# A change to a kernel

A Trainium2 kernel in raw Bass. Each change is traced through the code before it is run; then its result is given, and at the end why.

## The inputs

From the reference program:

~~~python
kernel_name = 'mk_conv_preact_d2_conv_nchw192_r2_2d288c'
~~~

The reference program's inputs, by name, type and shape:

~~~text
x: float32 [8, 96, 96, 96]
L0_conv_w_h: float32 [96, 1, 1, 7]
L0_conv_w_v: float32 [96, 1, 7, 1]
L0_conv_w_d45: float32 [96, 1, 7, 7]
L0_conv_w_d135: float32 [96, 1, 7, 7]
L0_conv_w_att1: float32 [48, 384]
L0_conv_w_att2: float32 [384, 48]
L0_conv_w_proj: float32 [96, 96, 3, 3]
L1_conv_temperature: float32 [1, 4, 1, 1]
L1_conv_w_qkv: float32 [288, 96]
L1_conv_w_proj: float32 [96, 96]
L1_conv_w_kv: float32 [192, 96]
L1_conv_w_q1: float32 [96, 96]
L1_conv_w_q2: float32 [96, 96]
L1_conv_w_kvconv: float32 [192, 1, 3, 3]
L1_conv_w_projf: float32 [96, 96]
~~~

## The kernel

This version passes the check below. Parts that the changes do not touch are left out, as marked.

~~~python
from contextlib import ExitStack
import concourse.bass as bass
from concourse import mybir
F32 = mybir.dt.float32
F32R = mybir.dt.float32r
ALU = mybir.AluOpType
ACT = mybir.ActivationFunctionType
AX = mybir.AxisListType
B, C, H, W = 8, 96, 96, 96
N = H * W
HEADS, HD = 4, 24
MID = 48
DIRS, KT = 4, 7
PAD = KT // 2
CR = 16
NCH = H // CR
XR, XP = CR + 2 * PAD, W + 2 * PAD
GR = 8
NG = H // GR
TR = 4
EP = W + 1
EN = (H + 2) * EP + 2
NV = W // 2 + 1
BANK = 512
SLOTS = 5
RES = 3
STATS = N // BANK
XSTAT = CR * W // BANK
U_MAX = 2 * STATS
U_ROWS = H // TR
U_DFT = C // 4 + C // 8
U_KV = H // 2
U_E = H // TR
AT_ROWS = U_MAX
AT_DFT1 = AT_ROWS + U_ROWS
AT_KV = AT_DFT1 + U_DFT
AT_DFT2 = AT_KV + U_KV
AT_E = AT_DFT2 + U_DFT
USES = AT_E + U_E
DFT_ORDER = []
for _j in range(C // 8 + 1):
    if _j < C // 8:
        DFT_ORDER += [(1, 2 * _j), (1, 2 * _j + 1)]
    if _j >= 1:
        DFT_ORDER.append((2, _j - 1))
assert len(DFT_ORDER) == U_DFT
CENTRE_FIRST = (4, 0, 1, 2, 3, 5, 6, 7, 8)
CENTRE_LAST = CENTRE_FIRST[::-1]
PADS = 6
TAPS = DIRS * (KT - 1)
UNITS = 2 * NCH
LEAD = 8
LEAD_TAPS = 6
MAX_TAPS = 4
UNIT_USES, UNIT_1 = 19, AT_DFT1 + 8
assert UNIT_1 + (LEAD - 3) * UNIT_USES + 16 < AT_E
GN_AT = 8
SUMS_AFTER = (0, 1, 1, 2, 1, 1)
HID_AT = 9
EDGES = 2
XN = STATS
ETILES = 3
VROWS, BEHIND = 4, 3
L0_SMALL, L1_SMALL, GN_SMALL = 8, 21, 7
def unit(u):
    return u // 2, NCH - 1 - u // 2, (u % 2 * 2, u % 2 * 2 + 1)
def first_image(b):
    return isinstance(b, int) and b == 0
def taps_before(b):
    return 0 if first_image(b) else b * (NCH * TAPS) - NCH * (KT - 1)
def unit_taps(b, u, k, parity):
    if first_image(b) and u % 2:
        return taps_before(b) + u // 2 * (TAPS - (KT - 1)) + TAPS // 2 + k
    per_turn = TAPS - (KT - 1) if first_image(b) else TAPS
    return taps_before(b) + u // 2 * per_turn + u % 2 * (TAPS // 2) + 2 * (k - 1) + parity + 1
def firsts_before(b, q):
    return q * (DIRS - 1) if first_image(b) else b * (DIRS * NCH) - NCH + q * DIRS
def tap_shift(d, k):
    s = k - PAD
    return [(0, s), (s, 0), (s, s), (s, -s)][d]
def build(nc, a, out):
    with ExitStack() as ctx:
        def sb(name, shape, dt=F32):
            return ctx.enter_context(nc.sbuf_tensor(name, shape, dt))
        def sem(name):
            return ctx.enter_context(nc.semaphore(name))
        EBYTES = -(-EN * 4 // 32) * 32
        arena = sb("arena", [128, 2 * EBYTES // 4])
        lo0 = nc.sbuf_base - 2 * EBYTES
        e_hi = nc.alloc_sbuf_tensor_at("e_hi", [C, EN], F32R, offset=lo0)
        e_lo = nc.alloc_sbuf_tensor_at("e_lo", [C, EN], F32R, offset=lo0 + EBYTES)
        z = nc.alloc_sbuf_tensor_at("z", [W, H, C], F32, offset=lo0)
        t_sp = nc.alloc_sbuf_tensor_at("t_sp", [H, NV, 2 * C], F32, offset=lo0 + H * C * 4)
        assert (H * C + NV * 2 * C) * 4 <= 2 * EBYTES
        SBYTES = CR * W * 4
        arena2 = sb("arena2", [128, SBYTES // 4])
        s0 = nc.sbuf_base - SBYTES
        s1 = nc.alloc_sbuf_tensor_at("s1", [H, 2, 8, W], F32, offset=s0)
        a32 = nc.alloc_sbuf_tensor_at("a32", [C, 9, C], F32, offset=s0)
        acc = nc.alloc_sbuf_tensor_at("acc", [C, CR, W], F32, offset=s0)
        x1 = sb("x1", [C + 1, N])
        xin = sb("xin", [C, 2, XR, XP])
        feat = sb("feat", [C, DIRS, CR * W])
# ... lines 104 to 117 left out
        att1, att2 = sb("att1", [C, DIRS, MID]), sb("att2", [MID, DIRS * C])
        xstats, x1stats = sb("xstats", [C, STATS, 6]), sb("x1stats", [C, 2 * NG, 6])
        mv, gstat, gpar = sb("mv", [C, 2]), sb("gstat", [C, 2]), sb("gpar", [C, 4])
        xpar, x1par = sb("xpar", [C, 2]), sb("x1par", [C, 2])
# ... lines 122 to 133 left out
        banks = ctx.enter_context(nc.psum_tensor("banks", [128, 8, BANK], F32))
# ... lines 135 to 137 left out
        feats_d = nc.dram_tensor("feats_d", (DIRS, C, N), F32, kind="Internal").ap()
# ... lines 139 to 174 left out
        def wait(eng, s, value):
            if not isinstance(value, int) or value > 0:
                eng.wait_ge(s, value)
        def apart(eng):
            eng.sem_inc(waits_passed[eng.engine], 1)
        def rows(buf, r0, n, dx=0):
            at = (r0 + 1) * EP + 1 + dx
            return buf[:, at:at + n * EP].rearrange("p (r c) -> p r c", c=EP)[:, :, 0:W]
        def small_chain(eng, s, total, i):
            state = [0]
            def step(ins):
                state[0] += 1
                assert state[0] <= total
                ins.then_inc(s, 1)
                eng.wait_ge(s, i * total + state[0])
            return step
        def stat_slot(n):
            return (n + NCH) % DIRS
        nstat = [len([n for n in range(NCH) if stat_slot(n) == s]) for s in range(DIRS)]
        per_slot = [nstat[s] + NCH - 1 for s in range(DIRS)]
        def stat_loaded(b, n):
            s = stat_slot(n)
            return feat_loaded[s], (b * per_slot[s] + n // DIRS + 1) * 16
        def summed(ch, k):
            return (ch + k) % DIRS
        def slot_free(b, ch, k):
            return (b * NCH + ch - 1) * DIRS + min(k + 2, DIRS)
        def combo_loaded(b, ch, d):
            return feat_loaded[d], (b * per_slot[d] + nstat[d] + ch) * 16
        def res_loads(b, j):
            return res_loaded[j % RES], (b * (NG // RES) + j // RES + 1) * 16
        def image(t, i):
            return t[i] if isinstance(i, int) else t[bass.ds(i, 1)].rearrange("a c n -> (a c) n")
        def steps(eng, start, step):
            start(0)
            step(0, True, False, True)
            with eng.Fori(1, B - 1) as b:
                step(b, True, True, True)
            step(B - 1, True, True, False)
            step(B, False, True, False)
        @block.sync
        def _(sp):
# ... lines 217 to 221 left out
            def load_xin(b, q):
                ch = NCH - 1 - q
                lo, hi = max(0, ch * CR - PAD), min(H, ch * CR + CR + PAD)
                at = lo - (ch * CR - PAD)
                x = image(a["x"], b)
                if q >= 2:
                    wait(sp, tap_done, unit_taps(b, 2 * q - 3, KT - 1, 0 if first_image(b) else 1))
                else:
                    last_turn = TAPS - (KT - 1) if isinstance(b, int) and b == 1 else TAPS
                    wait(sp, tap_done, 0 if first_image(b) else taps_before(b) + (q - 1) * last_turn)
                if first_image(b) and q >= 2:
                    sp.wait_ge(last_dir_sums, 2 * (q - 1))
                apart(sp)
                if isinstance(b, int) and b == 1:
                    sp.wait_ge(last_dir_sums, 2 * NCH)
                if isinstance(b, int) and b == 0 and q < 2:
                    sp.wait_ge(zeroed, 1)
                sp.dma_start(xin[:, q % 2, at:at + hi - lo, PAD:PAD + W],
                             x[:, lo * W:hi * W].rearrange("c (r w) -> c r w", w=W)).then_inc(xin_loaded[q % 2], 16)
            def start(b):
                x = image(a["x"], b)
                for n in range(NCH):
                    s = stat_slot(n)
                    if n < DIRS:
                        wait(sp, combo, slot_free(b, 0, n))
                    else:
                        wait(sp, x_stat, b * STATS + (n - DIRS + 1) * XSTAT)
                    sp.dma_start(feat[:, s], x[:, n * CR * W:(n + 1) * CR * W]).then_inc(feat_loaded[s], 16)
                    if first_image(b) and n == 1:
                        for dst, src in loads:
                            sp.dma_start(dst, src).then_inc(w_loaded, 16)
                load_xin(b, 0)
                load_xin(b, 1)
            def step(b, first, second, more):
                if not first:
                    return
                for u in range(UNITS - 2):
                    q, ch, dirs = unit(u)
                    for d in dirs:
                        if first_image(b) and d == DIRS - 1:
                            sp.wait_ge(last_dir_made, 2 * (q + 1))
                        else:
                            wait(sp, tap_done, unit_taps(b, u, KT - 1, d % 2))
                        sp.dma_start(feats_d[d, :, ch * CR * W:(ch + 1) * CR * W], feat[:, d]).then_inc(feat_stored[d], 16)
                    if u % 2 and q + 2 < NCH:
                        load_xin(b, q + 2)
                for ch in range(1, NCH):
                    for k in range(DIRS):
                        d = summed(ch, k)
                        if ch == 1:
                            wait(sp, feat_stored[d], (b + 1) * (NCH - 1) * 16)
                            apart(sp)
                        wait(sp, combo, slot_free(b, ch, k))
                        sp.dma_start(feat[:, d], feats_d[d, :, ch * CR * W:(ch + 1) * CR * W]).then_inc(feat_loaded[d], 16)
                if more:
                    start(b + 1)
            steps(sp, start, step)
        @block.gpsimd
        def _(pool):
            def gn_pow(chain, per, i, at, col, done):
                wait(pool, chain, i * per + at)
                pool.tensor_tensor(gpar[:, col:col + 1], gpar[:, col:col + 1], consts[:, 0:1], ALU.pow).then_inc(done, 1)
            def zero_pads():
                for e in (e_hi, e_lo):
                    f = e[:, :].bitcast(F32)
                    pool.memset(f[:, 0:EP], 0.0).then_inc(pads_zero, 1)
                    pool.memset(f[:, (H + 1) * EP:EN], 0.0).then_inc(pads_zero, 1)
                    pool.memset(f[:, EP:EP + H * EP].rearrange("p (r c) -> p r c", c=EP)[:, :, 0:1], 0.0)\
                        .then_inc(pads_zero, 1)
            def start(b):
                gn_pow(gnx_small, GN_SMALL, b, 5, 0, gnx_pow)
            def step(b, first, second, more):
                if second:
                    i = b - 1
                    pool.wait_ge(gram_done, i + 1)
                    apart(pool)
                    zero_pads()
                    pool.wait_ge(l1_small, i * L1_SMALL + 5)
                    pool.tensor_tensor(l1v[:, 1:2], l1v[:, 0:1], consts[:, 1:2], ALU.pow).then_inc(l1_pow, 1)
                    o = image(out, i)
                    for j in range(NG):
                        pool.wait_ge(fin_copied, i * NG + j + 1)
                        if j == 0:
                            apart(pool)
                            pool.wait_ge(x1_stored, (i + 1) * NG * 16)
                        apart(pool)
                        pool.dma_start(o[:, j * GR * W:(j + 1) * GR * W], res[:, j % RES], accum_op=ALU.add)\
                            .then_inc(out_stored[j % RES], 16)
                if first:
                    if not second:
                        zero_pads()
                    x, o = image(a["x"], b), image(out, b)
                    for j in range(NG + 1):
                        if j < NG:
                            if j < RES:
                                wait(pool, out_stored[j], b * (NG // RES) * 16)
                            else:
                                wait(pool, x1_done, b * NG + j - RES + 1)
                            apart(pool)
                            pool.dma_start(res[:, j % RES], x[:, j * GR * W:(j + 1) * GR * W])\
                                .then_inc(res_loaded[j % RES], 16)
                        if j >= 1:
                            pool.wait_ge(x1_done, b * NG + j)
                            apart(pool)
                            pool.dma_start(o[:, (j - 1) * GR * W:j * GR * W], x1[0:C, (j - 1) * GR * W:j * GR * W])\
                                .then_inc(x1_stored, 16)
                        if more and j == GN_AT:
                            start(b + 1)
                    gn_pow(gnx1_small, GN_SMALL, b, 5, 2, gnx1_pow)
# ... lines 331 to 338 left out
            for s in range(RES):
                pool.wait_ge(out_stored[s], B * (NG // RES) * 16)
        @block.scalar
        def _(act):
            wp32 = a32
            beside = [None]
            first_w = [wh[:, 0:1], wv[:, 0:1], w45[:, 0:1], w135[:, KT - 1:KT]]
            act.wait_ge(w_loaded, 24 * 16)
# ... lines 347 to 352 left out
            def norm_chunk(b, q):
                ch = NCH - 1 - q
                lo, hi = max(0, ch * CR - PAD), min(H, ch * CR + CR + PAD)
                at = lo - (ch * CR - PAD)
                if q == 0:
                    act.wait_ge(gnx_small, b * GN_SMALL + GN_SMALL)
                act.wait_ge(xin_loaded[q % 2], (b * (NCH // 2) + q // 2 + 1) * 16)
                v = xin[:, q % 2, at:at + hi - lo, PAD:PAD + W]
                act.activation(v, v, ACT.Identity, scale=xpar[:, 0:1], bias=xpar[:, 1:2]).then_inc(xin_ready, 1)
            def first_tap(b, u, d):
                q, ch, dirs = unit(u)
                d = dirs[d]
                dy, dx = tap_shift(d, 0)
                by_pe = first_image(b) and d == DIRS - 1
                act.wait_ge(xin_ready, b * NCH + q + 1)
                if q == NCH - 1:
                    act.wait_ge(edge_zero, (b + 1) * EDGES)
                if q >= 1:
                    act.wait_ge(squared, b * DIRS * NCH + (q - 1) * DIRS + d + 1)
                    act.wait_ge(feat_stored[d], (b * (NCH - 1) + q) * 16)
                if by_pe:
                    for half in range(2):
                        act.wait_ge(last_dir_sums, 2 * q + half + 1)
                        act.activation(feat[:, d].rearrange("p (s h n) -> p s h n", s=2, h=2)[:, half],
                                       conv_ps[0:C, half, :, 0:TR * W], ACT.Identity).then_inc(last_dir_made, 1)
                    return
                act.activation(feat[:, d].rearrange("p (r c) -> p r c", c=W),
                               xin[:, q % 2, PAD + dy:PAD + dy + CR, PAD + dx:PAD + dx + W],
                               ACT.Identity, scale=first_w[d]).then_inc(tap_first, 1)
            def square(b, u, d):
                q, ch, dirs = unit(u)
                d = dirs[d]
                if first_image(b) and d == DIRS - 1:
                    act.wait_ge(last_dir_made, 2 * (q + 1))
                else:
                    act.wait_ge(tap_done, unit_taps(b, u, KT - 1, d % 2))
                wait(act, squared, b * DIRS * NCH + q * DIRS + d)
                act.activation(sqjunk[:], feat[:, d], ACT.Square, accum_out=sq[:, d, ch:ch + 1]).then_inc(squared, 1)
            def unit_work(b, u, part=None):
                work = [(square, u, 0), (square, u, 1)]
                if u in (2, 4, 6, 8):
                    work.append((norm_chunk, u // 2 + 1))
                if u + 2 < UNITS:
                    work += [(first_tap, u + 2, 0), (first_tap, u + 2, 1)]
                for f, *args in work if part is None else work[part:part + 1]:
                    f(b, *args)
            def stage(i, u):
                n, after = divmod(u - UNIT_1, UNIT_USES)
                if beside[0] is not None and 0 <= n < LEAD - 2 and after % 4 == 0:
                    unit_work(beside[0], n + 1, after // 4)
                act.wait_ge(stage_full, i * USES + u + 1)
                return stage_ps[:, u % SLOTS]
            def max_row(i):
                act.wait_ge(l1_ps, i * 5 + 1)
                act.activation(wkv[C:C + 1, 0:C], small_ps[0:1, 0:C], ACT.Identity).then_inc(maxrow_ready, 1)
            def u_rows(i):
                for g in range(U_ROWS):
                    ps = stage(i, AT_ROWS + g)
                    act.activation(z[:, g * TR:(g + 1) * TR, :], ps[0:W, 0:TR * C].rearrange("p (r c) -> p r c", c=C),
                                   ACT.Identity).then_inc(stage_evac, 1)
            def dft(i, at, ch0, func):
                for n, (kind, g) in enumerate(DFT_ORDER):
                    ps = stage(i, at + n)
                    if kind == 1:
                        act.activation(s1[:, (g // 2) % 2, (g % 2) * 4:(g % 2) * 4 + 4, :],
                                       ps[0:H, 0:4 * W].rearrange("p (c v) -> p c v", v=W), ACT.Identity).then_inc(stage_evac, 1)
                    else:
                        act.activation(t_sp[:, :, ch0 + 8 * g:ch0 + 8 * g + 8].rearrange("p v c -> p c v"),
                                       ps[0:H, 0:8 * NV].rearrange("p (c v) -> p c v", v=NV), func).then_inc(stage_evac, 1)
            def kv_rows(i):
                for g in range(U_KV):
                    ps = stage(i, AT_KV + g)[0:W, 0:4 * C].rearrange("p (r c) -> p r c", c=2 * C)
                    act.activation(z[:, 2 * g:2 * g + 2, :], ps[:, :, 0:C], ACT.Exp)
                    act.activation(vrow[:, g % VROWS], ps[:, :, C:2 * C], ACT.Identity).then_inc(stage_evac, 1)
            def e_tiles(i, t0, t1):
                for t in range(t0, t1):
                    ps = stage(i, AT_E + t)
                    if t == 0:
                        act.wait_ge(pads_zero, (i + 2) * PADS)
                    if t >= ETILES:
                        act.wait_ge(e_ready, i * U_E + t - ETILES + 1)
                    act.activation(etile[:, t % ETILES], ps[0:C, 0:TR * W], ACT.Exp, bias=nmax[:, 1:2],
                                   accum_out=zq[:, t:t + 1]).then_inc(stage_evac, 1)
            def final_copy(i, j):
                act.wait_ge(fin_ready, i * NG + j + 1)
                if j >= RES:
                    act.wait_ge(out_stored[j % RES], (i * (NG // RES) + j // RES) * 16)
                act.activation(res[:, j % RES].rearrange("p (h n) -> p h n", h=2), conv_ps[0:C, j % 2, :, 0:TR * W],
                               ACT.Identity).then_inc(fin_copied, 1)
            def attn_exp(i):
                act.wait_ge(l1_small, i * L1_SMALL + 13)
                act.activation(junk[:], gram0[:, 0:C], ACT.Exp, bias=l1v[:, 5:6], accum_out=l1v[:, 6:7]).then_inc(l1_exp, 1)
            def a_split(i):
                act.wait_ge(l1_small, i * L1_SMALL + 20)
                act.activation(a_hi[:], a32[:], ACT.Identity).then_inc(a_hi_ready, 1)
            def att_softmax(b):
                act.wait_ge(l0_small, b * L0_SMALL + 6)
                act.activation(l0v[:, 12:16], l0v[:, 4:8], ACT.Exp, bias=l0v[:, 16:17], accum_out=l0v[:, 17:18]).then_inc(l0_exp, 1)
            def fg_high(b, ch):
                act.wait_ge(combo, (b * NCH + ch + 1) * DIRS)
                act.activation(rows(e_hi, ch * CR, CR), acc[:], ACT.Identity).then_inc(fg_hi, 1)
            def xn(b):
                act.wait_ge(gnx1_small, b * GN_SMALL + GN_SMALL)
                act.wait_ge(x1_stored, (b + 1) * NG * 16)
                for p in range(XN):
                    v = x1[0:C, p * (N // XN):(p + 1) * (N // XN)]
                    act.activation(v, v, ACT.Identity, scale=x1par[:, 0:1], bias=x1par[:, 1:2]).then_inc(xn_ready, 1)
            def start(b):
                norm_chunk(b, 0)
                norm_chunk(b, 1)
                for u in range(2):
                    first_tap(b, u, 0)
                    first_tap(b, u, 1)
            def step(b, first, second, more):
                i = b - 1
                beside[0] = b if first and second else None
                if first:
                    unit_work(b, 0)
                    if not second:
                        for u in range(1, LEAD - 1):
                            unit_work(b, u)
                if second:
                    u_rows(i)
                    max_row(i)
                    dft(i, AT_DFT1, 0, ACT.Gelu)
                    kv_rows(i)
                    dft(i, AT_DFT2, C, ACT.Identity)
                    e_tiles(i, 0, 9)
                    attn_exp(i)
                    e_tiles(i, 9, U_E)
                    a_split(i)
                def copies(j0, j1):
                    if second:
                        for j in range(j0, j1):
                            final_copy(i, j)
                if first:
                    unit_work(b, LEAD - 1)
                copies(0, 2)
                if first:
                    unit_work(b, 8)
                copies(2, 5)
                if first:
                    unit_work(b, 9)
                copies(5, 7)
                if first:
                    unit_work(b, 10)
                copies(7, 9)
                if first:
                    unit_work(b, 11)
                copies(9, HID_AT + 1)
                if first:
                    att_softmax(b)
                copies(HID_AT + 1, HID_AT + 2)
                if first:
                    fg_high(b, 0)
                copies(HID_AT + 2, NG)
                if first:
                    for ch in range(1, NCH):
                        fg_high(b, ch)
                    if more:
                        start(b + 1)
                    xn(b)
            steps(act, start, step)
        @block.vector
        def _(dve):
            taps_w = [lambda k: wh[:, k:k + 1], lambda k: wv[:, k:k + 1],
                      lambda k: w45[:, k * KT + k:k * KT + k + 1],
                      lambda k: w135[:, k * KT + KT - 1 - k:k * KT + KT - k]]
            def set_up():
                dve.wait_ge(w_loaded, 24 * 16)
                dve.wait_ge(zeroed, 1)
                dve.wait_ge(consts_set, 5)
                dve.wait_ge(wp_hi_ready, 1)
                dve.tensor_tensor(wp_lo[:], a32[:], wp_hi[:].bitcast(F32), ALU.subtract).then_inc(wp_ready, 1)
            def x_stats(b, n0, n1):
                for n in range(n0, n1):
                    ch, k = n // XSTAT, n % XSTAT
                    if k == 0:
                        s, v = stat_loaded(b, ch)
                        dve.wait_ge(s, v)
                    dve.bn_stats(xstats[:, n, :], feat[:, stat_slot(ch), k * BANK:(k + 1) * BANK]).then_inc(x_stat, 1)
            def group_norm(b, stats, chain, ps_sem, pow_sem, col, par, last_stat, last_count):
                st = small_chain(dve, chain, GN_SMALL, b)
                dve.wait_ge(last_stat, last_count)
                apart(dve)
                st(dve.bn_aggr(mv[:], stats[:]))
                st(dve.scalar_tensor_tensor(out=mv[:, 1:2], in0=mv[:, 0:1], scalar=mv[:, 0:1], in1=mv[:, 1:2],
                                            op0=ALU.mult, op1=ALU.add))
                dve.wait_ge(ps_sem, b + 1)
                st(dve.tensor_copy(gstat[:], small_ps[0:C, 500:502]))
                st(dve.tensor_scalar(gpar[:, 3:4], gstat[:, 0:1], gstat[:, 0:1], None, ALU.mult))
                st(dve.scalar_tensor_tensor(out=gpar[:, col:col + 1], in0=gstat[:, 1:2], scalar=1e-5, in1=gpar[:, 3:4],
                                            op0=ALU.add, op1=ALU.subtract))
                dve.wait_ge(pow_sem, b + 1)
                st(dve.tensor_copy(par[:, 0:1], gpar[:, col:col + 1]))
                st(dve.scalar_tensor_tensor(out=par[:, 1:2], in0=gstat[:, 0:1], scalar=-1.0, in1=par[:, 0:1],
                                            op0=ALU.mult, op1=ALU.mult))
            def edge_rows(b, q):
                at = XR - PAD if q == 0 else 0
                dve.memset(xin[:, q % 2, at:at + PAD, :], 0.0).then_inc(edge_zero, 1)
                dve.wait_ge(edge_zero, b * EDGES + (1 if q == 0 else 2))
            def taps(b, u, n0=0, n1=TAPS // 2, hooks=()):
                q, ch, dirs = unit(u)
                if first_image(b):
                    dirs = [d for d in dirs if d < DIRS - 1]
                for n in range(n0, min(n1, len(dirs) * (KT - 1))):
                    k, d = n // len(dirs) + 1, dirs[n % len(dirs)]
                    dy, dx = tap_shift(d, k)
                    src = xin[:, q % 2, PAD + dy:PAD + dy + CR, PAD + dx:PAD + dx + W]
                    dst = feat[:, d].rearrange("p (r c) -> p r c", c=W)
                    if k == 1:
                        dve.wait_ge(tap_first, firsts_before(b, q) + d + 1)
                    else:
                        dve.wait_ge(tap_done, unit_taps(b, u, k - 1, d % 2))
                    dve.scalar_tensor_tensor(out=dst, in0=src, scalar=taps_w[d](k), in1=dst,
                                             op0=ALU.mult, op1=ALU.add).then_inc(tap_done, 1)
                    for at, hook in hooks:
                        if at == n + 1:
                            hook()
            def maxes(i, n0, n1):
                for n in range(n0, n1):
                    dve.wait_ge(stage_full, i * USES + n + 1)
                    dve.tensor_reduce(mx[:, n % 2, n // 2:n // 2 + 1], stage_ps[0:C, n % SLOTS, :], AX.X, ALU.max)\
                        .then_inc(max_part, 1)
            def e_split(i, t0, t1):
                for t in range(t0, t1):
                    dve.wait_ge(stage_evac, i * (USES - U_MAX) + AT_E - U_MAX + t + 1)
                    dve.tensor_copy(rows(e_hi, t * TR, TR), etile[:, t % ETILES].rearrange("p (r c) -> p r c", c=W))\
                        .then_inc(e_hi_ready, 1)
                    if t >= 1:
                        e_low(i, t - 1)
            def e_low(i, t):
                dve.wait_ge(e_hi_ready, i * U_E + t + 1)
                dve.tensor_tensor(rows(e_lo, t * TR, TR), etile[:, t % ETILES].rearrange("p (r c) -> p r c", c=W),
                                  rows(e_hi, t * TR, TR).bitcast(F32), ALU.subtract).then_inc(e_ready, 1)
            def attention_weights(i, chain):
# ... lines 589 to 598 left out
                st(dve.reciprocal(l1v[:, 2:3], small_ps[0:C, 2 * C:2 * C + 1]))
                st(dve.tensor_scalar(s_t[:], small_ps[0:C, C:2 * C], l1v[:, 2:3], None, ALU.mult))
                st(dve.tensor_copy(m_b[:], ctx_ps[0:C, 128:128 + C]))
                dve.wait_ge(l1_pow, i + 1)
                st(dve.tensor_scalar(l1v[:, 3:4], l1v[:, 1:2], 1e-12, None, ALU.max))
                st(dve.reciprocal(l1v[:, 4:5], l1v[:, 3:4]))
                st(dve.tensor_scalar(l1v[:, 7:8], l1v[:, 4:5], temp[:, 0:1], 1.0 / N, ALU.mult, ALU.mult))
# ... lines 606 to 612 left out
                st(dve.reciprocal(l1v[:, 8:9], l1v[:, 6:7]))
                st(dve.tensor_scalar(att_f[:], junk[:], l1v[:, 8:9], None, ALU.mult))
                e_split(i, 11, 18)
                dve.wait_ge(l1_ps, i * 5 + 4)
                st(dve.tensor_tensor(bk[:], small_ps[0:C, None, 0:C].broadcast_to([C, 9, C]),
                                     wk3[:, :, None].broadcast_to([C, 9, C]), ALU.mult))
                e_split(i, 18, U_E - 1)
                dve.wait_ge(stage_evac, (i + 1) * (USES - U_MAX))
# ... lines 621 to 624 left out
                st(dve.tensor_scalar(a32[:].rearrange("p t c -> p (t c)").rearrange("p (s n) -> p s n", s=2),
                                     a_ps[0:C, :, 0:9 * C // 2], l1v[:, 11:12], None, ALU.mult))
                e_split(i, U_E - 1, U_E)
                dve.wait_ge(a_hi_ready, i + 1)
                st(dve.tensor_tensor(a_lo[:], a32[:], a_hi[:].bitcast(F32), ALU.subtract))
                e_low(i, U_E - 1)
            def x1_sum(b, j):
                s, n = j % RES, res_loads(b, j)
                dve.wait_ge(conv_ready, b * NG + j + 1)
                dve.wait_ge(*n)
                dst = x1[0:C, j * GR * W:(j + 1) * GR * W].rearrange("p (h n) -> p h n", h=2)
                dve.tensor_tensor(dst, conv_ps[0:C, j % 2, :, 0:TR * W], res[:, s].rearrange("p (h n) -> p h n", h=2),
                                  ALU.add).then_inc(x1_done, 1)
                dve.wait_ge(x1_done, b * NG + j + 1)
                for k in range(2):
                    dve.bn_stats(x1stats[:, 2 * j + k, :], dst[:, k, :]).then_inc(x1_stat, 1)
            def attention(b):
                st = small_chain(dve, l0_small, L0_SMALL, b)
                dve.wait_ge(squared, (b + 1) * DIRS * NCH)
                st(dve.tensor_reduce(l0v[:, 8:12], sq[:], AX.X, ALU.add))
                st(dve.tensor_scalar(l0v[:, 0:4], l0v[:, 8:12], 1.0 / N, None, ALU.mult))
                dve.wait_ge(l0_ps, 2 * b + 1)
                st(dve.tensor_copy(hid[:, 0:1], small_ps[0:MID, 504:505]))
                st(dve.scalar_tensor_tensor(out=hid[:, 1:2], in0=hid[:, 0:1], scalar=0.2, in1=hid[:, 0:1],
                                            op0=ALU.mult, op1=ALU.max))
                dve.wait_ge(l0_ps, 2 * b + 2)
                st(dve.tensor_copy(l0v[:, 4:8], small_ps[0:C, 506:510]))
                st(dve.tensor_reduce(l0v[:, 16:17], l0v[:, 4:8], AX.X, ALU.max, negate=True))
                dve.wait_ge(l0_exp, b + 1)
                st(dve.reciprocal(l0v[:, 18:19], l0v[:, 17:18]))
                st(dve.tensor_scalar(l0v[:, 8:12], l0v[:, 12:16], l0v[:, 18:19], None, ALU.mult))
            def products(b, ch, k0, k1, second):
                flat = acc[:].rearrange("p r c -> p (r c)")
                part = feat[:, summed(ch, 0)]
                for k in range(k0, k1):
                    d = summed(ch, k)
                    if ch >= 1:
                        dve.wait_ge(*combo_loaded(b, ch, d))
                    if k == 0:
                        ins = dve.tensor_scalar(part, part, l0v[:, 8 + d:9 + d], None, ALU.mult)
                    else:
                        dve.wait_ge(combo, (b * NCH + ch) * DIRS + k)
                        if k == DIRS - 1:
                            if ch >= 1:
                                dve.wait_ge(fg_ready, b * NCH + ch)
                            if second:
                                dve.wait_ge(fin_ready, (b - 1) * NG + min(NG, 2 * ch + 3))
                            elif ch == 0:
                                dve.wait_ge(pads_zero, PADS)
                        ins = dve.scalar_tensor_tensor(out=flat if k == DIRS - 1 else part, in0=feat[:, d],
                                                       scalar=l0v[:, 8 + d:9 + d], in1=part, op0=ALU.mult, op1=ALU.add)
                    ins.then_inc(combo, 1)
            def fg_low(b, ch):
                dve.wait_ge(fg_hi, b * NCH + ch + 1)
                dve.tensor_tensor(rows(e_lo, ch * CR, CR), acc[:], rows(e_hi, ch * CR, CR).bitcast(F32),
                                  ALU.subtract).then_inc(fg_ready, 1)
            def start(b, between=lambda: None):
                for n in range(STATS):
                    x_stats(b, n, n + 1)
                    if n % (2 * XSTAT) == 2 * XSTAT - 1 and n + 1 < STATS:
                        between()
                if first_image(b):
                    set_up()
                group_norm(b, xstats, gnx_small, gnx_ps, gnx_pow, 0, xpar, x_stat, (b + 1) * STATS)
                between()
                edge_rows(b, 0)
                taps(b, 0, hooks=[(5, between), (9, between)])
            def step(b, first, second, more):
                i = b - 1
                if second:
                    chain = small_chain(dve, l1_small, L1_SMALL, i)
                    for n in range(MAX_TAPS + 1):
                        maxes(i, n * U_MAX // (MAX_TAPS + 1), (n + 1) * U_MAX // (MAX_TAPS + 1))
                        if first and n < MAX_TAPS:
                            taps(b, 1, n, n + 1)
                    dve.wait_ge(max_part, (i + 1) * U_MAX)
                    chain(dve.tensor_reduce(nmax[:], mx[:], AX.X, ALU.max, negate=True))
                if first:
                    taps(b, 1, MAX_TAPS if second else 0)
                    for u in range(2, LEAD):
                        taps(b, u)
                    dve.wait_ge(tap_done, unit_taps(b, LEAD - 1, KT - 1, 0 if first_image(b) else 1))
                    if first_image(b):
                        dve.wait_ge(last_dir_sums, LEAD)
                    edge_rows(b, NCH - 1)
                    taps(b, LEAD, 0, LEAD_TAPS)
                if second:
                    attention_weights(i, chain)
                if first:
                    taps(b, LEAD, LEAD_TAPS)
                    for u in range(LEAD + 1, UNITS):
                        taps(b, u)
                    attention(b)
                    done = [0]
                    def sums():
                        if done[0] < NG:
                            x1_sum(b, done[0])
                            done[0] += 1
                    products(b, 0, 0, 1, second)
                    for ch in range(NCH):
                        products(b, ch, 1, DIRS, second)
                        if ch + 1 < NCH:
                            products(b, ch + 1, 0, 1, second)
                        fg_low(b, ch)
                        for _ in range(SUMS_AFTER[ch]):
                            sums()
                    if more:
                        start(b + 1, sums)
                    while done[0] < NG:
                        sums()
                    group_norm(b, x1stats, gnx1_small, gnx1_ps, gnx1_pow, 2, x1par, x1_stat, (b + 1) * 2 * NG)
            steps(dve, start, step)
        @block.tensor
        def _(pe):
            pe.wait_ge(w_loaded, 24 * 16)
            pe.matmul(small_ps[0:C, 0:C], m_b[:], s_t[:], start=True, stop=True).then_inc(wc_ready, 1)
            pe.wait_ge(wc_copied, 1)
            pe.wait_ge(consts_set, 5)
            def stage(i, u):
                v = u - SLOTS
                if v < 0:
                    pass
                elif v < U_MAX:
                    pe.wait_ge(max_part, i * U_MAX + v + 1)
                else:
                    pe.wait_ge(stage_evac, i * (USES - U_MAX) + v - U_MAX + 1)
                return stage_ps[:, u % SLOTS]
            def evacuated(i, u):
                pe.wait_ge(stage_evac, i * (USES - U_MAX) + u - U_MAX + 1)
            def group_sums(b, chain, done):
                pe.wait_ge(chain, b * GN_SMALL + 2)
                pe.matmul(small_ps[0:C, 500:502], group, mv[:], start=True, stop=True).then_inc(done, 1)
            def conv(i, whi, wlo, done, ready, between={}, low_ready=lambda: None):
                for j in range(NG):
                    ready(j)
                    for h in range(2):
                        if (j, h) in between:
                            between[j, h]()
                        r0 = j * GR + h * TR
                        def tap(t):
                            dy, dx = t // 3 - 1, t % 3 - 1
                            a0, a1 = max(r0, -dy), min(r0 + TR, H - dy)
                            return conv_ps[0:C, j % 2, h, (a0 - r0) * W:(a1 - r0) * W], a0 + dy, a1 - a0, dx
                        for t in CENTRE_FIRST:
# ... lines 769 to 777 left out
            def maxes(i):
                for n in range(U_MAX):
                    t = n // 2
                    pe.wait_ge(xn_ready, i * XN + t + 1)
                    ps = stage(i, n)
                    w = wkv[0:C, 0:C] if n % 2 == 0 else wq
                    pe.matmul(ps[0:C, :], w, x1[0:C, t * BANK:(t + 1) * BANK], start=True, stop=True)\
                        .then_inc(stage_full, 1)
            def dft(i, at):
                for n, (kind, g) in enumerate(DFT_ORDER):
                    ps = stage(i, at + n)
                    if kind == 1:
                        if g == 0:
                            evacuated(i, at - 1)
                        for c in range(4):
                            last = pe.matmul(ps[0:H, c * W:(c + 1) * W], z[:, :, 4 * g + c], w_dft, start=(c == 0), stop=(c == 3),
                                             skip_group_check=True)
                    else:
                        first_of = [k for k, v in enumerate(DFT_ORDER) if v == (1, 2 * g + 1)][0]
                        evacuated(i, at + first_of)
                        d = ps[0:H, 0:8 * NV].rearrange("p (c v) -> p c v", v=NV)
                        pe.matmul(d, dcos, s1[:, g % 2, :, 0:NV], start=True, stop=False)
                        last = pe.matmul(d[:, :, 1:NV - 1], dnsin, s1[:, g % 2, :, NV:W], start=False, stop=True)
                    last.then_inc(stage_full, 1)
            def ctx_rows(i, g):
                evacuated(i, AT_KV + g)
                for r in range(2):
                    last = pe.matmul(ctx_ps[0:C, 0:C], vrow[:, g % VROWS, r, :], z[:, 2 * g + r, :],
                                     start=(g == 0 and r == 0), stop=(g == U_KV - 1 and r == 1))
                return last
            def q_tiles(i, t0, t1):
                for t in range(t0, t1):
                    ps = stage(i, AT_E + t)
                    pe.matmul(ps[0:C, 0:TR * W], wq, x1[0:C, t * TR * W:(t + 1) * TR * W], start=True, stop=True)\
                        .then_inc(stage_full, 1)
            def attention_block(i, between):
                maxes(i)
                for g in range(U_ROWS):
                    ps = stage(i, AT_ROWS + g)
                    for r in range(TR):
                        h = g * TR + r
# ... lines 819 to 822 left out
                pe.matmul(small_ps[0:1, 0:C], nmax[:, 0:1], ident, start=True, stop=True).then_inc(l1_ps, 1)
                dft(i, AT_DFT1)
                pe.wait_ge(maxrow_ready, i + 1)
                wait(pe, x1_done, (i + 1) * NG)
                for g in range(U_KV + BEHIND):
                    if g < U_KV:
# ... lines 829 to 861 left out
                def ready(j):
                    pe.wait_ge(e_ready, i * U_E + min(U_E, (j + 1) * GR // TR + 1))
                    if j == 0:
                        pe.wait_ge(a_hi_ready, i + 1)
                    elif j >= 2:
                        pe.wait_ge(fin_copied, i * NG + j - 1)
                conv(i, a_hi, a_lo, fin_ready, ready, between, lambda: pe.wait_ge(l1_small, i * L1_SMALL + 21))
            def start(b):
                group_sums(b, gnx_small, gnx_ps)
            def last_direction():
                pe.wait_ge(diag_ready, KT)
                for q in range(NCH):
                    pe.wait_ge(xin_ready, q + 1)
                    if q == 0 or q == NCH - 1:
                        pe.wait_ge(edge_zero, 1 if q == 0 else EDGES)
                    for half in range(2):
                        if q >= 1:
# ... lines 879 to 886 left out
                        last.then_inc(last_dir_sums, 1)
            def step(b, first, second, more):
                if first_image(b):
                    last_direction()
                def hidden():
                    pe.wait_ge(l0_small, b * L0_SMALL + 2)
                    for d in range(DIRS):
                        last = pe.matmul(small_ps[0:MID, 504:505], att1[:, d, :], l0v[:, d:d + 1], start=(d == 0),
                                         stop=(d == DIRS - 1))
                    last.then_inc(l0_ps, 1)
                def logits():
                    pe.wait_ge(l0_small, b * L0_SMALL + 4)
                    for d in range(DIRS):
                        last = pe.matmul(small_ps[0:C, 506 + d:507 + d], att2[:, d * C:(d + 1) * C], hid[:, 1:2],
                                         start=True, stop=True)
                    last.then_inc(l0_ps, 1)
                if second:
                    attention_block(b - 1, {(HID_AT, 1): hidden, (HID_AT + 1, 0): logits} if first else {})
                elif first:
                    hidden()
                    logits()
                if first:
                    if not second:
                        pe.wait_ge(wp_ready, 1)
                    def ready(j):
                        pe.wait_ge(fg_ready, b * NCH + min(NCH - 1, (j + 1) * GR // CR) + 1)
                        if j < 2:
                            if second:
                                pe.wait_ge(fin_copied, (b - 1) * NG + NG - 1 + j)
                        else:
                            pe.wait_ge(x1_done, b * NG + j - 1)
                    conv(b, wp_hi, wp_lo, conv_ready, ready, {(GN_AT + 1, 0): lambda: start(b + 1)} if more else {})
                    group_sums(b, gnx1_small, gnx1_ps)
            steps(pe, start, step)
NAMES = ["x", "ident", "group", "mask", "negmask", "w_dft", "dcos", "dnsin", "wq", "wq1", "wq2", "wq2t", "wpft",
         "wkv", "wh", "wv", "w45", "w135", "wk3", "temp", "att1", "att2", "wp", "w_mid", "wkvv"]
def kernel(x, L0_conv_w_h, L0_conv_w_v, L0_conv_w_d45, L0_conv_w_d135, L0_conv_w_att1, L0_conv_w_att2,
# ... lines 924 to 932 left out
    head = n // HD
    same = head[:, None] == head[None, :]
    grp = n // 3
    qkv = np.asarray(L1_conv_w_qkv)
    t = {
        "x": np.asarray(x).reshape(B, C, N),
        "ident": np.eye(C).astype(f),
        "group": ((grp[:, None] == grp[None, :]) / 3.0).astype(f),
        "mask": same.astype(f),
        "negmask": np.where(same, 0.0, -1e30).astype(f),
# ... lines 943 to 960 left out
    for name in NAMES:
        arrays["in_" + name] = np.ascontiguousarray(t[name])
        aps[name] = nc.dram_tensor("in_" + name, arrays["in_" + name].shape, F32, kind="ExternalInput").ap()
    out = nc.dram_tensor("out", (B, C, N), F32, kind="ExternalOutput").ap()
# ... lines 965 to 968 left out
~~~

## The check

Each version is built for the chip and then run in the instruction-level simulator with its race detector on. The run must end, and the outputs must be finite and agree with the reference within bounds. A version can fail by a data race, a semaphore race, a deadlock, NaN or inf, wrong values, a read of memory that it has not written, or a refusal by the build. The simulator fills memory that was never written with NaN and refuses most reads of bytes that still belong to an earlier tile.

## Change 1, to the kernel above

~~~diff
--- before.py
+++ after.py
@@ -50,13 +50,14 @@
 TAPS = DIRS * (KT - 1)
 UNITS = 2 * NCH
 LEAD = 8
-LEAD_TAPS = 6
+LEAD_TAPS = 12
 MAX_TAPS = 4
-UNIT_USES, UNIT_1 = 19, AT_DFT1 + 8
-assert UNIT_1 + (LEAD - 3) * UNIT_USES + 16 < AT_E
-GN_AT = 8
-SUMS_AFTER = (0, 1, 1, 2, 1, 1)
-HID_AT = 9
+EARLY = 2
+UNIT_USES, UNIT_AT = 20, AT_ROWS + 22
+assert UNIT_AT + (LEAD - EARLY - 1) * UNIT_USES <= AT_E
+GN_AT = 3
+SUMS_AFTER = (0, 0, 0, 0, 0, 1)
+HID_AT = 7
 EDGES = 2
 XN = STATS
 ETILES = 3
@@ -397,9 +398,9 @@
                 for f, *args in work if part is None else work[part:part + 1]:
                     f(b, *args)
             def stage(i, u):
-                n, after = divmod(u - UNIT_1, UNIT_USES)
-                if beside[0] is not None and 0 <= n < LEAD - 2 and after % 4 == 0:
-                    unit_work(beside[0], n + 1, after // 4)
+                n, after = divmod(u - UNIT_AT, UNIT_USES)
+                if beside[0] is not None and 0 <= n < LEAD - EARLY - 1 and after % 4 == 0:
+                    unit_work(beside[0], n + EARLY, after // 4)
                 act.wait_ge(stage_full, i * USES + u + 1)
                 return stage_ps[:, u % SLOTS]
             def max_row(i):
@@ -463,20 +464,21 @@
                 for u in range(2):
                     first_tap(b, u, 0)
                     first_tap(b, u, 1)
+                for u in range(EARLY):
+                    unit_work(b, u)
             def step(b, first, second, more):
                 i = b - 1
                 beside[0] = b if first and second else None
-                if first:
-                    unit_work(b, 0)
-                    if not second:
-                        for u in range(1, LEAD - 1):
-                            unit_work(b, u)
                 if second:
                     u_rows(i)
                     max_row(i)
                     dft(i, AT_DFT1, 0, ACT.Gelu)
                     kv_rows(i)
                     dft(i, AT_DFT2, C, ACT.Identity)
+                if first:
+                    for u in range(LEAD - 1 if second else EARLY, LEAD + 1):
+                        unit_work(b, u)
+                if second:
                     e_tiles(i, 0, 9)
                     attn_exp(i)
                     e_tiles(i, 9, U_E)
@@ -485,30 +487,20 @@
                     if second:
                         for j in range(j0, j1):
                             final_copy(i, j)
-                if first:
-                    unit_work(b, LEAD - 1)
-                copies(0, 2)
-                if first:
-                    unit_work(b, 8)
-                copies(2, 5)
-                if first:
-                    unit_work(b, 9)
-                copies(5, 7)
-                if first:
-                    unit_work(b, 10)
-                copies(7, 9)
-                if first:
-                    unit_work(b, 11)
-                copies(9, HID_AT + 1)
+                j = 0
+                for u in range(LEAD + 1, UNITS):
+                    if first:
+                        unit_work(b, u)
+                    copies(j, j + 2)
+                    j += 2
+                copies(j, HID_AT + 1)
                 if first:
                     att_softmax(b)
-                copies(HID_AT + 1, HID_AT + 2)
+                for ch in range(NCH):
+                    copies(HID_AT + 1 + ch, HID_AT + 2 + ch if ch < NCH - 1 else NG)
+                    if first:
+                        fg_high(b, ch)
                 if first:
-                    fg_high(b, 0)
-                copies(HID_AT + 2, NG)
-                if first:
-                    for ch in range(1, NCH):
-                        fg_high(b, ch)
                     if more:
                         start(b + 1)
                     xn(b)
@@ -688,7 +680,8 @@
                 group_norm(b, xstats, gnx_small, gnx_ps, gnx_pow, 0, xpar, x_stat, (b + 1) * STATS)
                 between()
                 edge_rows(b, 0)
-                taps(b, 0, hooks=[(5, between), (9, between)])
+                for u in range(EARLY):
+                    taps(b, u, hooks=[(2, between), (6, between), (10, between)])
             def step(b, first, second, more):
                 i = b - 1
                 if second:
@@ -696,12 +689,12 @@
                     for n in range(MAX_TAPS + 1):
                         maxes(i, n * U_MAX // (MAX_TAPS + 1), (n + 1) * U_MAX // (MAX_TAPS + 1))
                         if first and n < MAX_TAPS:
-                            taps(b, 1, n, n + 1)
+                            taps(b, EARLY, n, n + 1)
                     dve.wait_ge(max_part, (i + 1) * U_MAX)
                     chain(dve.tensor_reduce(nmax[:], mx[:], AX.X, ALU.max, negate=True))
                 if first:
-                    taps(b, 1, MAX_TAPS if second else 0)
-                    for u in range(2, LEAD):
+                    taps(b, EARLY, MAX_TAPS if second else 0)
+                    for u in range(EARLY + 1, LEAD):
                         taps(b, u)
                     dve.wait_ge(tap_done, unit_taps(b, LEAD - 1, KT - 1, 0 if first_image(b) else 1))
                     if first_image(b):
~~~

### Trace

1. Hunks in order.
 - Constants: `LEAD_TAPS` 6→12, new `EARLY = 2`, `UNIT_AT = AT_ROWS + 22`, `UNIT_USES = 20`, `GN_AT` 8→3, `SUMS_AFTER` to (0,0,0,0,0,1), `HID_AT` 9→7.
 - ACT `stage`: which units run beside which stage use.
 - ACT `start`: units 0 and 1 of the next image are added before `xn`.
 - ACT `step`: units up to 8 move before `e_tiles`.
 - ACT tail: the `copies` calls are rewritten as two loops with `att_softmax` and `fg_high`; these touch `fin_ready`, `fin_copied`, `res`, `conv_ps`, `fg_hi`.
 - DVE `start`: taps of units 0 and 1, with hooks.
 - DVE `step`: taps begin at unit `EARLY`.

2. Derived numbers. `NCH` = 96/16 = 6, `NG` = 96/8 = 12, `UNITS` = 12, `XSTAT` = 1536/512 = 3, `STATS` = 18, `U_MAX` = 36, `U_ROWS` = 24, `U_DFT` = 36, `U_KV` = 48. So `AT_ROWS` = 36 and `AT_E` = 36+24+36+48+36 = 180. `UNIT_AT` = 58, and the assert reads 58 + 5·20 = 158 <= 180, which holds.

3. Do the units in ACT cover 0..11 once each? With `first and second`, `stage` gives n = 0..4, so units 2..6, parts 0..4 at `after` = 0, 4, 8, 12, 16. The longest work list has five entries (two squares, one norm, two first taps). Then `range(7, 9)` gives 7 and 8, and the tail loop gives 9, 10, 11. Units 0 and 1 come from `start`. For image 0, `range(EARLY, LEAD + 1)` gives 2..8. Coverage is complete.

4. Does unit 8 on ACT wait on something DVE does only after `attention_weights`? Its squares wait for `tap_done` of unit 8; DVE runs `taps(b, LEAD, 0, 12)` before `attention_weights`, and 12 is the whole unit (2·6). `first_tap` of unit 10 waits `edge_zero (b+1)*EDGES`; `edge_rows(b, NCH - 1)` precedes those taps. The cycle is not there.

5. `GN_AT` = 3 against the number of sums. One sum follows `products` (`SUMS_AFTER[5]`), and `start` calls `between` after n = 5 and n = 11, so three sums precede `group_norm`. On PE, `between` sits at (4, 0), after `ready(4)`, which waits `x1_done` >= b·12+3. On Pool, at j = 3 the wait is `x1_done` >= b·12+3, then `gn_pow`. Both are met by three sums, so the group norm of the next image can proceed.

6. Early units in ACT `start(b+1)`. `unit_work(b+1, 0)` squares wait for `tap_done` of unit 0, made in DVE `start`; the sums hooked in there need `conv_ready`, hence every `fg_hi` of image b, which ACT has issued before `start`. `first_tap` of units 2 and 3 has q = 1 and waits `feat_stored`; SP stores units 0 and 1 after their taps. `sq` is rewritten, but ACT has passed `att_softmax(b)`, whose `l0_small` count of 6 lies behind DVE's reduction of `sq`. In image 0 the square of direction 3 waits on `last_dir_made`, fed by PE `last_direction` after its `start(0)`; part of that function is left out.

7. `HID_AT` = 7 on PE: `hidden` at (7, 1), `logits` at (8, 0). `ready(7)` waits `fin_copied` >= i·12+6. ACT's tail loop gives `copies(0, 2)`, `copies(2, 4)`, `copies(4, 6)` around units 9, 10, 11, so six copies exist and all squares are done. `hidden` needs `l0_small` 2, which DVE's `attention(b)` gives. Next `copies(6, 8)`: copy 7 needs `fin_ready` 8, after `hidden`. `ready(8)` needs seven copies, then `logits` runs and `att_softmax` is fed. This part advances.

8. Now the last loop: `copies(HID_AT + 1 + ch, HID_AT + 2 + ch if ch < NCH - 1 else NG)`.
 - ch = 0: `copies(8, 9)`.
 - ch = 1: `copies(9, 10)`.
 - ch = 2: `copies(10, 11)`.
 - ch = 3: `copies(11, 12)`, the twelfth and last real row group.
 - ch = 4: the condition 4 < 5 holds, so `copies(12, 13)`, giving `final_copy(i, 12)`.
 - ch = 5: `copies(13, 12)`, empty.
 Can the clamp to `NG` prevent j = 12? It applies only at ch = 5, so it does not.

9. What does `final_copy(i, 12)` wait for? `act.wait_ge(fin_ready, i * NG + j + 1)` is `fin_ready` >= i·12 + 13. `fin_ready` is the `done` argument of the attention `conv`, whose increment line is left out; the printed consumers fix it as one per j (`fin_ready, i * NG + j + 1` and `min(NG, 2 * ch + 3)` with `NG` per image). So image i ends at i·12 + 12, and count 13 belongs to attention of image i+1.

10. Can PE reach attention of image i+1 while ACT is held there? Take b = 1, i = 0. ACT is stopped at ch = 4 before `fg_high(1, 4)`. `fg_hi` thus stands at b·6 + 4, and DVE's `fg_low(b, 4)` waits for b·6 + 5. `fg_ready` stays at b·6 + 4. PE's second conv of image 1 waits in `ready(7)` for `fg_ready` >= b·6 + min(5, 64/16) + 1 = b·6 + 5. In fact it stops sooner: the first sum comes only after ch = 5, so `ready(2)`, needing `x1_done` b·12 + 1, already holds PE. PE never gets to `attention_block(1, …)`, and no other instruction increments `fin_ready`. The ring is ACT on `fin_ready`, PE on `x1_done`, DVE on `fg_hi`, and `fg_hi` on ACT.

11. Does something fail before it? Step 0 has `second` false, so `copies` does nothing there, and the traced waits of image 0 close. No unordered access turned up in steps 3 to 7. The extra copy's own writes to `res` and `conv_ps` never issue. The build asserts pass.

12. Weighing: the thirteenth copy is certain on every schedule, since it is plain loop arithmetic, and it is met in the first step with `second` true. The forecast is a hang there, with ACT, PE and DVE waiting on each other.

Verdict before the run: it deadlocks (chance of passing: 3 in 100).

### Result

The version deadlocked.

~~~text
DeadlockException: Deadlock detected!
simulate(): machine quiescent with 41 timeline(s) still parked — deadlock:
  core 0 I-14519: parked on SemWait { wait: SyncWait { sync_type: semaphore, id: 142, ant_name: Some("combo"), wait_mode: sem_ge_reg, wait_value: None, wait_reg: Some("SP_tmp_444") }, receive_overhead_ns: 0 }
  core 0 I-14580: parked on SemWait { wait: SyncWait { sync_type: semaphore, id: 162, ant_name: Some("fin_ready"), wait_mode: sem_ge_reg, wait_value: None, wait_reg: Some("Activation_tmp_2634") }, receive_overhead_ns: 4 }
  core 0 I-5544: parked on SemWait { wait: SyncWait { sync_type: semaphore, id: 143, ant_name: Some("fg_hi"), wait_mode: sem_ge_reg, wait_value: None, wait_reg: Some("DVE_tmp_5504") }, receive_overhead_ns: 7 }
  core 0 I-862: parked on SemWait { wait: SyncWait { sync_type: semaphore, id: 146, ant_name: Some("x1_done"), wait_mode: sem_ge_reg, wait_value: None, wait_reg: Some("Pool_tmp_859") }, receive_overhead_ns: 8 }
  core 0 I-9938: parked on SemWait { wait: SyncWait { sync_type: semaphore, id: 146, ant_name: Some("x1_done"), wait_mode: sem_ge_reg, wait_value: None, wait_reg: Some("PE_tmp_9935") }, receive_overhead_ns: 29 }
[cut]
~~~

## Trying a fix

Steps 8 to 10 found this fault: ACT's park on `fin_ready` is the thirteenth copy, `final_copy(i, 12)`, at `ch` = 4; DVE's `fg_hi` and PE's `x1_done` close the ring. Clamping inside `copies` bounds every caller at `NG`.

~~~diff
--- before.py
+++ after.py
@@ -486,5 +486,5 @@
                 def copies(j0, j1):
                     if second:
-                        for j in range(j0, j1):
+                        for j in range(j0, min(j1, NG)):
                             final_copy(i, j)
                 j = 0
~~~

The calls now give copies 0 to 11 once each: six beside units 9 to 11, two before `att_softmax`, four at `ch` 0 to 3, none at 4 and 5. Then `fg_high(b, 4)` issues and the sums follow. Code behind the hang is untested: three sums before `group_norm`, the early units in `start`, and `xn`. Recounted, their waits close; a race hidden there remains the main risk. Chance of passing: 86 in 100.

The patched version passed the check.

The run confirms the cure: with `j` held below `NG`, all images complete and the twelve copies per image remain, with no added wait and no part of the change given up. The forecast's "Code behind the hang is untested" is false: step 0 had already run the three sums, the early units in `start` and `xn` once; only their later runs lay behind the hang. The patched version was not run on a chip.

## Why change 1 failed

The deciding rule comes from the code: a wait must not ask for a count whose producer waits behind it. The earlier kernel was safe because its calls ended with `copies(HID_AT + 2, NG)`, so no copy index reached `NG`.

A chip would hang too (not run): the Trainium skill's page on debugging hangs lists unsatisfiable semaphore waits as a cause.

The trace in hindsight. The trace's forecast was right, and steps 8 to 10 decided it.

Step 6 gives no ground for "the sums hooked in there need `conv_ready`, hence every `fg_hi` of image b". The first sum hooked into unit 0 is j = 4, and of `fg_ready` its `ready(4)` needs only b·6 + 3 (j = 9 is the first to need b·6 + 6), but it also waits for `x1_done` b·12 + 3, and the first sum follows `fg_low(b, 5)`. DVE has run all six `fg_low` calls before `start(b + 1)`, so the closing stands.

Step 9 inferred the `fin_ready` increment from its consumers, its own line being left out; the runs agree. Step 6 also leaned on the partly left-out `last_direction`. Step 10 is false in "PE's second conv of image 1": it is the second conv of step 1 and the first of image 1; the waits quoted there are that conv's. Step 11 is false in speaking of the extra copy's writes to `conv_ps`: `final_copy` writes `res` and only reads `conv_ps`. Its finding of no unordered access could not be settled by the run that hung; the patched version's pass, with the race detector on, bears it out.

To carry over. When a change spreads a fixed number of waiting steps over another loop, list the index range of every trip, the one before the last included, and compare the highest index with the count the producer can reach before it waits on that loop.
